# A change to a kernel

A Trainium2 kernel in Tile for eight cores. Each change is traced through the code before it is run; then its result is given, and at the end why.

## The inputs

From the reference program:

~~~python
kernel_name = 'mk_pixart_resid_d1_seqx_r4_3f8715'
~~~

The reference program's inputs, by name, type and shape, before any split over the cores:

~~~text
x: bfloat16 [16, 128, 256]
ctx_1024: bfloat16 [16, 128, 256]
condB_tau: bfloat16 [16]
fside_BxS2_0: bfloat16 [16, 128]
L0_xcond_Wq: bfloat16 [256, 256]
L0_xcond_bq: bfloat16 [256]
L0_xcond_Wk: bfloat16 [256, 256]
L0_xcond_bk: bfloat16 [256]
L0_xcond_Wv: bfloat16 [256, 256]
L0_xcond_bv: bfloat16 [256]
L0_xcond_Wo: bfloat16 [256, 256]
L0_xcond_bo: bfloat16 [256]
L0_ffn_W1: bfloat16 [8, 256, 1024]
L0_ffn_b1: bfloat16 [8, 1024]
L0_ffn_W2: bfloat16 [8, 1024, 256]
L0_ffn_b2: bfloat16 [8, 256]
L0_ffn_Wr: bfloat16 [256, 8]
L0_ffn_br: bfloat16 [8]
~~~

## The kernel

This version passes the check below.

~~~python
import concourse.bass as bass
from concourse import mybir
from concourse.libnrt import PhysicalAddress, get_dma_mask_from_physical, logical_to_physical_core_id
BF = mybir.dt.bfloat16
F32 = mybir.dt.float32
F16 = mybir.dt.float16
I32 = mybir.dt.int32
U32 = mybir.dt.uint32
AF = mybir.ActivationFunctionType
OP = mybir.AluOpType
AX = mybir.AxisListType
ET = mybir.EngineType
def input_shard_spec():
    c = ("core_a", "core_b", "hbm")
    return {
        "x": (c, None, None),
        "ctx_1024": (c, None, None),
        "condB_tau": (c,),
        "fside_BxS2_0": (c, None),
    }
def kernel(tc, ins, outs):
    nc = tc.nc
    with (
        tc.sbuf_pool(name="const", bufs=1) as cp,
        tc.sbuf_pool(name="work", bufs=2) as wp,
        tc.tile_pool(name="ps", bufs=1, space=bass.MemoryType.PSUM) as pp,
        tc.manual_schedule(engines={ET.PE, ET.DVE, ET.Activation, ET.Pool, ET.SP}),
    ):
        body(tc, nc, ins, outs[0], cp, wp, pp)
def body(tc, nc, ins, out, cp, wp, pp):
    nbuf = {"A": 2, "B": 3, "C": 2, "D": 1}
    def psum(tag, shape, dt=F32):
        return pp.tile(shape, dt, name="ps" + tag, tag=tag, bufs=nbuf[tag])
    def sb(name, shape, dt=BF):
        return cp.tile(shape, dt, name=name)
    vcopy = nc.vector.tensor_copy
    acopy = nc.scalar.copy
    mm = nc.tensor.matmul
    def zero(eng, ap):
        eng.memset(ap.bitcast(U32), 0)
    x, ctx = sb("x", [128, 2, 256]), sb("ctx", [128, 2, 256])
    W = {n: sb("W" + n, [128, 2, 256]) for n in "qkvo"}
    def loadw(eng, n):
        eng.dma_start(out=W[n][:], in_=ins["L0_xcond_W" + n][:, :].rearrange("(t p) i -> p t i", p=128))
    ones = sb("ones", [128, 128])
    nc.gpsimd.memset(ones[:], 1.0)
    ident = sb("ident", [128, 128])
    nc.gpsimd.affine_select(out=ident[:], in_=ones[:], pattern=[[1, 128]], compare_op=OP.is_equal, fill=0.0, base=0, channel_multiplier=-1)
    warm = sb("warm", [128, 512])
    zero(nc.vector, warm[:])
    aug = sb("aug", [128, 2, 16, 32])
    augr = sb("augr", [128, 2, 2, 128])
    dl = sb("dl", [2, 2, 128])
    bop = sb("bop", [128, 256])
    zero(nc.gpsimd, aug[:])
    zero(nc.vector, dl[:])
    zero(nc.vector, bop[:])
    tau = sb("tau", [128, 2])
    bvb = sb("bvb", [128, 256])
    nc.sync.dma_start(out=x[:], in_=ins["x"][:, :, :].rearrange("b s d -> s b d"))
    nc.scalar.dma_start(out=ctx[:], in_=ins["ctx_1024"][:, :, :].rearrange("b s d -> s b d"))
    loadw(nc.sync, "k")
    nc.scalar.preload_act_table_set("natural_log_exp_and_others")
    loadw(nc.sync, "q")
    nc.sync.dma_start(out=tau[:], in_=ins["condB_tau"][:].unsqueeze(0).broadcast_to([128, 2]))
    nc.sync.dma_start(out=dl[1:2], in_=ins["fside_BxS2_0"][:, :].unsqueeze(0))
    nc.sync.dma_start(out=aug[0:1, 0, :, 0:16], in_=ins["L0_xcond_bq"][:].rearrange("(o h c) -> o h c", o=1, c=16))
    nc.sync.dma_start(out=aug[0:1, 1, :, 0:16], in_=ins["L0_xcond_bk"][:].rearrange("(o h c) -> o h c", o=1, c=16))
    loadw(nc.sync, "v")
    nc.sync.dma_start(out=bvb[:], in_=ins["L0_xcond_bv"][:].unsqueeze(0).broadcast_to([128, 256]))
    loadw(nc.sync, "o")
    nc.sync.dma_start(out=bop[0:1, :], in_=ins["L0_xcond_bo"][:].unsqueeze(0))
    wkT = sb("wkT", [128, 2, 16, 32])
    wqT = sb("wqT", [128, 2, 16, 32])
    zero(nc.vector, augr[:])
    nc.vector.memset(augr[0:2], 1.0)
    eps = sb("eps", [128, 1], F32)
    nc.vector.memset(eps[:], 1e-5)
    nc.gpsimd.memset(aug[0:2, :, :, 16:17], 1.0)
    nc.gpsimd.memset(aug[0:1, :, :, 16:17], 0.0)
    zero(nc.gpsimd, wkT[:])
    zero(nc.gpsimd, wqT[:])
    nc.gpsimd.tensor_scalar(augr[0:2, 1], dl[:], 0.25, None, OP.mult)
    nc.gpsimd.memset(augr[0:1, 1], 1.0)
    nc.gpsimd.tensor_scalar(augr[0:1, 0], tau[0:1, :].unsqueeze(2).broadcast_to([1, 2, 128]), 0.25, None, OP.mult)
    msp = sb("msp", [128, 8, 128])
    zero(nc.gpsimd, msp[:])
    nsel = sb("nsel", [128, 4, 128])
    nc.gpsimd.memset(nsel[:], -1.0)
    nc.gpsimd.affine_select(out=nsel[:], in_=nsel[:], pattern=[[1, 4], [0, 128]], compare_op=OP.is_equal, fill=0.0, base=0, channel_multiplier=-1)
    va = sb("va", [128, 2, 16, 17])
    for b in range(2):
        nc.gpsimd.memset(va[:, b, :, 16:17], 1.0)
    wr = sb("wr", [128, 2, 8])
    nc.gpsimd.dma_start(out=wr[:], in_=ins["L0_ffn_Wr"][:, :].rearrange("(t p) e -> p t e", p=128))
    brb = sb("brb", [128, 8])
    nc.gpsimd.dma_start(out=brb[:], in_=ins["L0_ffn_br"][:].unsqueeze(0).broadcast_to([128, 8]))
    b1r = sb("b1r", [128, 128])
    zero(nc.gpsimd, b1r[64:128])
    nc.gpsimd.dma_start(out=b1r[0:64], in_=ins["L0_ffn_b1"][:, :].rearrange("e (j p) -> (e j) p", p=128))
    b2 = sb("b2", [8, 256])
    nc.gpsimd.dma_start(out=b2[:], in_=ins["L0_ffn_b2"][:, :])
    land = [sb(f"land{b}", [128, 7, 256]) for b in range(2)]
    w1, w2 = [], []
    for e in range(8):
        a = sb(f"w1_{e}", [128, 2, 1024])
        nc.sync.dma_start(out=a[:], in_=ins["L0_ffn_W1"][e].rearrange("(k p) n -> p k n", p=128))
        w1.append(a)
        b = sb(f"w2_{e}", [128, 8, 256])
        nc.sync.dma_start(out=b[:], in_=ins["L0_ffn_W2"][e].rearrange("(j p) d -> p j d", p=128))
        w2.append(b)
    def const_regs(eng, vals):
        r = {}
        for v in vals:
            r[v] = eng.alloc_register(f"c{v}")
            eng.reg_mov(r[v], v)
        return r
    cT = const_regs(nc.tensor, (1, 2, 256))
    cA = const_regs(nc.scalar, (1, 2, 256))
    cV = const_regs(nc.vector, (1, 2, 256))
    pw_ = psum("C", [128, 512])
    for i in range(6):
        mm(pw_[:], lhsT=warm[:, 0:128], rhs=warm[:], start=True, stop=True)
    mv1 = sb("mv1", [128, 2, 2], F32)
    lv1 = sb("lv1", [128, 2], F32)
    rs1 = sb("rs1", [128, 2], F32)
    rt1 = sb("rt1", [128, 2], F32)
    xs = sb("xs", [128, 2, 256])
    for b in range(2):
        st = wp.tile([128, 6], F32, name="st")
        nc.vector.bn_stats(st[:], x[:, b, :])
        nc.vector.bn_aggr(mv1[:, b, :], st[:])
    nc.scalar.activation(lv1[:], mv1[:, :, 1], AF.Ln, bias=eps[:])
    nc.scalar.activation(rs1[:], lv1[:], AF.Exp, scale=-0.5)
    ctxT, xsT = sb("ctxT", [128, 2, 256]), sb("xsT", [128, 2, 256])
    wvT, woT = sb("wvT", [128, 2, 256]), sb("woT", [128, 2, 256])
    def transp(src, tag):
        ps = psum(tag, [128, 2, 256], BF)
        for kt in range(2):
            for t in range(2):
                nc.tensor.transpose(ps[:, kt, t * 128 : (t + 1) * 128], src[:, t, kt * 128 : (kt + 1) * 128], ident[:])
        return ps
    def pad(dst, ps, cpy):
        for kt in range(2):
            cpy(out=dst[:, kt, :, 0:16], in_=ps[:, kt, :].rearrange("p (h c) -> p h c", c=16))
    p_ctx = transp(ctx, "A")
    p_wk = transp(W["k"], "B")
    p_wq = transp(W["q"], "B")
    vcopy(out=ctxT[:], in_=p_ctx[:])
    pad(wkT, p_wk, acopy)
    nc.vector.scalar_tensor_tensor(rt1[:], rs1[:], 0.25, tau[:], OP.mult, OP.mult)
    for b in range(2):
        nc.vector.tensor_scalar(xs[:, b, :], x[:, b, :], mv1[:, b, 0:1], rt1[:, b : b + 1], OP.subtract, OP.mult)
    pad(wqT, p_wq, acopy)
    qt, kt_ = sb("qt", [128, 4, 256]), sb("kt", [128, 4, 256])
    def proj(i, wT, src, dst, o2, tag, cpy):
        ps = psum(tag, [128, 2, 256])
        for o in range(2):
            sl = slice((o2 * 2 + o) * 4, (o2 * 2 + o) * 4 + 4)
            mm(ps[:, o, :], lhsT=aug[:, i, sl, :], rhs=augr[:, i], start=True, stop=False)
            for k in range(2):
                mm(ps[:, o, :], lhsT=wT[:, k, sl, :], rhs=src[:, k, :], start=False, stop=(k == 1))
        cpy(out=dst[:, o2 * 2 : o2 * 2 + 2, :], in_=ps[:])
    p_wv = transp(W["v"], "A")
    proj(1, wkT, ctxT, kt_, 0, "B", acopy)
    p_xs = transp(xs, "D")
    vcopy(out=xsT[:], in_=p_xs[:])
    proj(1, wkT, ctxT, kt_, 1, "B", vcopy)
    acopy(out=wvT[:], in_=p_wv[:])
    proj(0, wqT, xsT, qt, 0, "B", vcopy)
    proj(0, wqT, xsT, qt, 1, "B", acopy)
    for t in land:
        zero(nc.gpsimd, t[:])
    tri = sb("tri", [128, 128])
    nc.gpsimd.affine_select(out=tri[:], in_=ones[:], pattern=[[1, 128]], compare_op=OP.is_ge, fill=0.0, base=0, channel_multiplier=-1)
    iota8 = sb("iota8", [128, 8], F32)
    nc.gpsimd.iota(iota8[:], pattern=[[1, 8]], base=0, channel_multiplier=0, allow_small_or_imprecise_dtypes=True)
    iota256 = sb("iota256", [128, 256])
    nc.gpsimd.iota(iota256[:], pattern=[[1, 256]], base=1, channel_multiplier=0, allow_small_or_imprecise_dtypes=True)
    iota512 = sb("iota512", [128, 512], F16)
    nc.gpsimd.iota(iota512[:], pattern=[[1, 512]], base=1, channel_multiplier=0, allow_small_or_imprecise_dtypes=True)
    row0 = sb("row0", [128, 128])
    zero(nc.gpsimd, row0[:])
    nc.gpsimd.memset(row0[0:1], 1.0)
    o256 = sb("o256", [128, 128])
    nc.gpsimd.memset(o256[:], 1.0 / 256.0)
    groups = [(b, j) for b in range(2) for j in range(4)]
    S, T, PO, PT, MT = {}, {}, {}, {}, {}
    def score(g, tag, l, r, dct):
        b, j = groups[g]
        ps = psum(tag, [128, 4, 128])
        rows = slice(32 * j, 32 * j + 32)
        tb = slice(b * 128, b * 128 + 128)
        for o in range(4):
            mm(ps[:, o, :], lhsT=l[rows, o, tb], rhs=r[rows, o, tb], start=(o == 0), stop=(o == 3), skip_group_check=True)
        dct[g] = ps
    def scores(g):
        score(g, "B", qt, kt_, S)
    def scoresT(g):
        score(g, "A", kt_, qt, T)
    def rowmax(g):
        with nc.allow_low_precision(reason="row max in bf16"):
            nc.vector.tensor_reduce(out=msp[:, g, 0:4], in_=S[g][:], axis=AX.X, op=OP.max)
    def turnmax(g):
        ps = psum("D", [128, 128])
        mm(ps[:], lhsT=msp[:, g, :], rhs=ident[:], start=True, stop=True)
        mt = wp.tile([128, 128], BF, name="mt", bufs=2)
        acopy(out=mt[:], in_=ps[:])
        MT[g] = mt
    def submax(g):
        for o in range(4):
            mm(T[g][:, o, :], lhsT=nsel[:, o, :], rhs=MT[g][:], start=False, stop=True, skip_group_check=True)
        pt = wp.tile([128, 4, 128], BF, name="pt", bufs=3)
        nc.scalar.activation(pt[:], T[g][:], AF.Exp)
        PT[g] = pt
    def pv(g):
        b, j = groups[g]
        if j == 0:
            PO[b] = psum("C", [128, 16, 17])
        for o in range(4):
            h = o * 4 + j
            mm(PO[b][:, h, :], lhsT=PT[g][:, o, :], rhs=va[:, b, h, :], start=True, stop=True)
    x2 = sb("x2", [128, 2, 256], F32)
    x2T = sb("x2T", [128, 2, 2, 128], F32)
    mv2 = sb("mv2", [128, 2, 2], F32)
    lv2 = sb("lv2", [128, 2], F32)
    rs2 = sb("rs2", [128, 2], F32)
    xl = sb("xl", [128, 2, 256])
    lg = sb("lg", [128, 2, 8], F32)
    mx = sb("mx", [128, 2, 8], F32)
    ix = sb("ix", [128, 2, 8], U32)
    AT, PR, PX = {}, {}, {}
    ATT = {}
    def norm(b):
        po = PO[b]
        rec = wp.tile([128, 16], F32, name="rec")
        nc.vector.reciprocal(rec[:], po[:, :, 16])
        at = wp.tile([128, 256], BF, name="at")
        nc.vector.tensor_tensor(at[:].rearrange("p (h c) -> p h c", c=16), po[:, :, 0:16], rec[:].unsqueeze(2).broadcast_to([128, 16, 16]), OP.mult)
        pt_ = psum("D", [128, 2, 128], BF)
        for k in range(2):
            nc.tensor.transpose(pt_[:, k, :], at[:, k * 128 : k * 128 + 128], ident[:])
        AT[b] = pt_
    def outproj0(b):
        pr = psum("A", [128, 256])
        mm(pr[:], lhsT=row0[:], rhs=bop[:], start=True, stop=False)
        mm(pr[:], lhsT=ident[:], rhs=x[:, b, :], start=False, stop=False)
        PR[b] = pr
    def turn(b):
        atT = wp.tile([128, 2, 128], BF, name="atT")
        vcopy(out=atT[:], in_=AT[b][:])
        ATT[b] = atT
    def outproj(b):
        for k in range(2):
            mm(PR[b][:], lhsT=ATT[b][:, k, :], rhs=woT[:, k, :], start=False, stop=(k == 1))
    def wide(b):
        px = psum("B", [128, 2, 128])
        for d in range(2):
            ds_ = slice(d * 128, d * 128 + 128)
            mm(px[:, d, :], lhsT=bop[:, ds_], rhs=row0[:], start=True, stop=False)
            mm(px[:, d, :], lhsT=x[:, b, ds_], rhs=ident[:], start=False, stop=False)
            for k in range(2):
                mm(px[:, d, :], lhsT=woT[:, k, ds_], rhs=ATT[b][:, k, :], start=False, stop=(k == 1))
        acopy(out=x2T[:, b], in_=px[:])
    def stats2(b):
        st = wp.tile([128, 6], F32, name="st")
        nc.vector.bn_stats(st[:], PR[b][:])
        nc.vector.bn_aggr(mv2[:, b, :], st[:])
        nc.scalar.activation(lv2[:, b : b + 1], mv2[:, b, 1:2], AF.Ln, bias=eps[:])
        nc.scalar.activation(rs2[:, b : b + 1], lv2[:, b : b + 1], AF.Exp, scale=-0.5)
    def logits_mm(b):
        pl = psum("B", [128, 8])
        for k in range(2):
            mm(pl[:], lhsT=x2T[:, b, k, :], rhs=wrc[:, k, :], start=(k == 0), stop=(k == 1))
        return pl
    def logits(b, pl):
        nc.vector.scalar_tensor_tensor(lg[:, b, :], pl[:], rs2[:, b : b + 1], brb[:], OP.mult, OP.add)
        nc.vector.max(mx[:, b, :], lg[:, b, :])
        nc.vector.max_index(ix[:, b, :], mx[:, b, :], lg[:, b, :])
    def ln2(b):
        nc.vector.tensor_scalar(xl[:, b, :], PR[b][:], mv2[:, b, 0:1], rs2[:, b : b + 1], OP.subtract, OP.mult)
    for b in range(2):
        ps = psum("C", [128, 256])
        for k in range(2):
            mm(ps[:], lhsT=ctxT[:, k, b * 128 : b * 128 + 128], rhs=wvT[:, k, :], start=(k == 0), stop=(k == 1))
        nc.vector.tensor_tensor(va[:, b, :, 0:16], ps[:].rearrange("p (h c) -> p h c", c=16), bvb[:].rearrange("p (h c) -> p h c", c=16), OP.add)
    for g in range(3):
        scores(g)
    scoresT(0)
    rowmax(0)
    p_wo = transp(W["o"], "A")
    turnmax(0)
    pm = psum("D", [128, 2, 8])
    for k in range(2):
        mm(pm[:, 0, :], lhsT=o256[:], rhs=wr[:, k, :], start=(k == 0), stop=(k == 1))
    wrc = sb("wrc", [128, 2, 8], F32)
    nc.vector.tensor_tensor(wrc[:], wr[:], pm[:, 0:1, :].broadcast_to([128, 2, 8]), OP.subtract)
    pb = psum("C", [128, 2, 8], BF)
    for k in range(2):
        nc.tensor.transpose(pb[:, k, :], b2[:, k * 128 : k * 128 + 128], ident[0:8, 0:8])
    b2T = sb("b2T", [128, 2, 8], F32)
    acopy(out=b2T[:], in_=pb[:])
    rowmax(1)
    for g in range(8):
        if g + 2 < 8:
            rowmax(g + 2)
        if g + 1 < 8:
            turnmax(g + 1)
        submax(g)
        if g == 0:
            acopy(out=woT[:], in_=p_wo[:])
        if g == 7:
            norm(0)
        if g >= 1:
            pv(g - 1)
        if g + 1 < 8:
            scoresT(g + 1)
        if g + 3 < 8:
            scores(g + 3)
    pv(7)
    outproj0(0)
    turn(0)
    outproj(0)
    norm(1)
    stats2(0)
    wide(0)
    outproj0(1)
    turn(1)
    outproj(1)
    wide(1)
    pl0 = logits_mm(0)
    stats2(1)
    pl1 = logits_mm(1)
    logits(0, pl0)
    ln2(0)
    logits(1, pl1)
    for b in range(2):
        acopy(out=x2[:, b, :], in_=PR[b][:])
    pwarm = psum("C", [128, 512])
    for i in range(2):
        mm(pwarm[:], lhsT=warm[:, 0:128], rhs=warm[:], start=True, stop=True)
    hot = sb("hot", [128, 2, 2, 2, 8])
    hs = sb("hs", [128, 2, 2, 8])
    io_b = iota8[:].unsqueeze(1).unsqueeze(1).broadcast_to([128, 2, 2, 8])
    ix_b = ix[:, :, 0:2].unsqueeze(3).broadcast_to([128, 2, 2, 8])
    nc.vector.tensor_tensor(hot[:, :, :, 0, :], io_b, ix_b, OP.is_equal)
    nc.vector.tensor_tensor(hs[:, :, 0], hot[:, :, 0, 0], hot[:, :, 1, 0], OP.add)
    ln2(1)
    nc.vector.tensor_tensor(hot[:, :, :, 1, :], io_b, ix_b, OP.is_gt)
    dd = sb("dd", [128, 2], F32)
    nc.vector.tensor_tensor(dd[:], mx[:, :, 1], mx[:, :, 0], OP.subtract)
    ex = sb("ex", [128, 2], F32)
    nc.scalar.activation(ex[:], dd[:], AF.Exp)
    junk = sb("junk", [128, 1], F32)
    nc.scalar.activation(junk[:], eps[:], AF.Gelu_apprx_tanh)
    pc = psum("B", [128, 4, 8])
    mm(pc[:, 2, :], lhsT=ones[:], rhs=hs[:, 0, 0], start=True, stop=False)
    mm(pc[:, 2, :], lhsT=ones[:], rhs=hs[:, 1, 0], start=False, stop=True)
    mm(pc[:, 0, :], lhsT=tri[:], rhs=hs[:, 0, 0], start=True, stop=True)
    mm(pc[:, 1, :], lhsT=tri[:], rhs=hs[:, 1, 0], start=True, stop=False)
    mm(pc[:, 1, :], lhsT=ones[:], rhs=hs[:, 0, 0], start=False, stop=True)
    ci = sb("ci", [1, 16], I32)
    nc.vector.tensor_scalar(ci[:, 0:8], pc[0:1, 2, :], 1.0, None, OP.max)
    posm = sb("posm", [128, 2, 8], F32)
    nc.vector.tensor_tensor(posm[:], pc[:, 0:2, :], hs[:, :, 0, :], OP.mult)
    why = "counts and prefix sums of 256 tokens' two experts each"
    def load(engs, lo, hi, mn, mxv):
        _, v = nc.values_load_multi_w_load_instructions(
            ci[0:1, lo:hi], engines=engs, min_val=mn, max_val=mxv, skip_runtime_bounds_check_because=why)
        return v
    for i in range(3):
        mm(pwarm[:], lhsT=warm[:, 0:128], rhs=warm[:], start=True, stop=True)
    cnt = load([ET.PE, ET.Activation], 0, 8, 1, 256)
    t1 = [nc.tensor.shape_register(3 * e) for e in range(8)]
    tb_ = [nc.tensor.shape_register(3 * e + 1) for e in range(8)]
    t2 = [nc.tensor.shape_register(3 * e + 2) for e in range(8)]
    a2 = [nc.scalar.shape_register(e) for e in range(8)]
    v1 = [nc.vector.shape_register(2 * e) for e in range(8)]
    v2 = [nc.vector.shape_register(2 * e + 1) for e in range(8)]
    def s1(c, n):
        return [(c[1], n), (c[1], c[1]), (c[1], c[1]), (c[1], c[1])]
    def s2(c, n):
        return [(c[1], n), (c[256], c[2]), (c[1], c[1]), (c[1], c[1])]
    def sbc(c, n):
        return [(0, n), (c[1], c[2]), (c[1], c[1]), (c[1], c[1])]
    pgm = sb("pgm", [128, 8, 2, 256])
    def onehot(e, engs):
        for b, eng in enumerate(engs):
            eng.tensor_scalar(pgm[:, e, b, :], iota256[:], posm[:, b, e : e + 1], None, OP.is_equal)
    yb = [sb(f"yb{i}", [128, 2, 256]) for i in range(2)]
    for t in yb:
        zero(nc.gpsimd, t[:])
    ys = sb("ys", [128, 2, 768])
    XG, H = {}, {}
    def gather(e):
        nc.tensor.move_shape([t1[e], tb_[e], t2[e]], [s1(cT, cnt[e]), sbc(cT, cnt[e]), s2(cT, cnt[e])])
        px = psum("A", [128, 2, 256])
        for k in range(2):
            for b in range(2):
                mm(px[:, k, :].shape_from_register(t1[e]), lhsT=xl[:, b, k * 128 : k * 128 + 128],
                   rhs=pgm[:, e, b, :].shape_from_register(t1[e]), start=(b == 0), stop=(b == 1))
        nc.vector.move_shape([v1[e], v2[e]], [s1(cV, cntV[e]), s2(cV, cntV[e])])
        xg = wp.tile([128, 2, 256], BF, name="xg", bufs=3)
        vcopy(out=xg[:].shape_from_register(v2[e]), in_=px[:].shape_from_register(v2[e]))
        XG[e] = xg
    def mlp1(e):
        nc.scalar.move_shape([a2[e]], [s2(cA, cnt[e])])
        h = wp.tile([128, 8, 256], BF, name="h")
        xg = XG[e]
        for j2 in range(4):
            ps = psum("BBBD"[j2], [128, 2, 256])
            c = e * 8 + j2 * 2
            mm(ps[:].shape_from_register(t2[e]), lhsT=b1r[:],
               rhs=ident[:, c : c + 2].unsqueeze(2).broadcast_to([128, 2, 256]).shape_from_register(tb_[e]),
               start=True, stop=False, skip_group_check=True)
            for jj in range(2):
                j = j2 * 2 + jj
                for k in range(2):
                    mm(ps[:, jj, :].shape_from_register(t1[e]), lhsT=w1[e][:, k, j * 128 : j * 128 + 128],
                       rhs=xg[:, k, :].shape_from_register(t1[e]), start=False, stop=(k == 1), skip_group_check=True)
            nc.scalar.activation(h[:, j2 * 2 : j2 * 2 + 2, :].shape_from_register(a2[e]), ps[:].shape_from_register(a2[e]), AF.Gelu_apprx_tanh)
        H[e] = h
    def mlp2(e):
        py = psum("C", [128, 2, 256])
        h = H[e]
        for dt in range(2):
            for j in range(8):
                mm(py[:, dt, :].shape_from_register(t1[e]), lhsT=w2[e][:, j, dt * 128 : dt * 128 + 128],
                   rhs=h[:, j, :].shape_from_register(t1[e]), start=(j == 0), stop=(j == 7))
        for dt in range(2):
            nc.vector.tensor_scalar(yb[e % 2][:, dt, :].shape_from_register(v1[e]), py[:, dt, :].shape_from_register(v1[e]), b2T[:, dt, e : e + 1], None, OP.add)
        vcopy(out=ys[:, :, bass.ds(off[e], 256)], in_=yb[e % 2][:])
    wts = sb("wts", [128, 2, 2], F32)
    pw = sb("pw", [128, 2, 512])
    sw = sb("sw", [128, 4, 2, 128])
    def weights():
        cpos = sb("cpos", [128, 2, 8], F32)
        nc.vector.tensor_tensor(cpos[:], pc[:, 0:2, 0:8], offs[:].unsqueeze(1).broadcast_to([128, 2, 8]), OP.add)
        sp4 = sb("sp4", [128, 2, 2, 8], F32)
        nc.vector.tensor_tensor(sp4[:], hot[:, :, :, 0, :], cpos[:].unsqueeze(2).broadcast_to([128, 2, 2, 8]), OP.mult)
        sp = sb("sp", [128, 2, 2], F32)
        nc.vector.tensor_reduce(out=sp[:], in_=sp4[:], axis=AX.X, op=OP.add)
        nc.vector.tensor_scalar(dd[:], ex[:], 1.0, None, OP.add)
        nc.vector.reciprocal(wts[:, :, 0], dd[:])
        nc.vector.tensor_tensor(wts[:, :, 1], ex[:], wts[:, :, 0], OP.mult)
        return sp
    def weighted(b, sp):
        pa_ = wp.tile([128, 512], BF, name="pwa")
        pb_ = wp.tile([128, 512], BF, name="pwb")
        nc.vector.tensor_scalar(pa_[:], iota512[:], sp[:, b, 0:1], wts[:, b, 0:1], OP.is_equal, OP.mult)
        nc.vector.tensor_scalar(pb_[:], iota512[:], sp[:, b, 1:2], wts[:, b, 1:2], OP.is_equal, OP.mult)
        nc.vector.tensor_tensor(pw[:, b, :], pa_[:], pb_[:], OP.add)
    def turn_weights(c2):
        pt2 = psum("A", [128, 2, 2, 128], BF)
        for c in range(2):
            for b in range(2):
                i = c2 * 2 + c
                nc.tensor.transpose(pt2[:, c, b, :], pw[:, b, i * 128 : i * 128 + 128], ident[:])
        vcopy(out=sw[:, c2 * 2 : c2 * 2 + 2], in_=pt2[:])
    VV, VP = (nc.vector, nc.vector), (nc.vector, nc.gpsimd)
    onehot(0, VV)
    onehot(1, VV)
    cntV = load([ET.DVE], 0, 8, 1, 256)
    gather(0)
    nc.vector.tensor_tensor(hs[:, :, 1], hot[:, :, 0, 1], hot[:, :, 1, 1], OP.add)
    for b in range(2):
        mm(pc[:, 3, :], lhsT=ones[:], rhs=hs[:, b, 1], start=(b == 0), stop=(b == 1))
    gather(1)
    vcopy(out=ci[:, 8:16], in_=pc[0:1, 3, :])
    offs = sb("offs", [128, 8], F32)
    vcopy(out=offs[:], in_=pc[:, 3, :])
    sp = weights()
    off = load([ET.DVE], 8, 16, 0, 512)
    onehot(2, VP)
    mlp1(0)
    for e in range(1, 8):
        if e < 7:
            gather(e + 1)
        if e < 6:
            onehot(e + 2, VP)
        mlp1(e)
        if e in (2, 3):
            weighted(e - 2, sp)
        if e in (5, 6):
            turn_weights(e - 5)
        mlp2(e - 1)
    mlp2(7)
    yr = sb("yr", [128, 4, 256])
    for c2 in range(2):
        pt2 = psum("AB"[c2], [128, 2, 2, 128], BF)
        for c in range(2):
            for dt in range(2):
                i = c2 * 2 + c
                nc.tensor.transpose(pt2[:, c, dt, :], ys[:, dt, i * 128 : i * 128 + 128], ident[:])
        (vcopy if c2 else acopy)(out=yr[:, c2 * 2 : c2 * 2 + 2], in_=pt2[:].rearrange("p c t f -> p c (t f)"))
    ob = [sb(f"ob{b}", [128, 256]) for b in range(2)]
    for b in range(2):
        po = psum("C", [128, 256])
        for c in range(4):
            mm(po[:], lhsT=sw[:, c, b, :], rhs=yr[:, c, :], start=(c == 0), stop=(c == 3))
        nc.vector.tensor_tensor(ob[b][:], po[:], x2[:, b, :], OP.add)
    with tc.collective(replica_groups=[list(range(8))], shared_outs=[t[:] for t in land], sems=2) as cc:
        for arm in tc.SwitchCoreId([ET.Pool]):
            rank = arm.logical % 8
            phys = [logical_to_physical_core_id(arm.logical - rank + r, arm.node_id_4, trn_type="TRN2") for r in range(8)]
            if rank == 0:
                cc.wait_entry_barrier(synchronizes=[t[:] for t in land])
                total = sum(bin(get_dma_mask_from_physical(phys[r], phys[0])).count("1") for r in range(1, 8))
                for b in range(2):
                    cc.wait_inc(cc.sems[b], total, acquire=[land[b][:]])
            else:
                pa = PhysicalAddress.from_phys(phys[0], node_id=arm.node_id_4)
                mask = get_dma_mask_from_physical(phys[rank], phys[0])
                for b in range(2):
                    cc.remote_dma(land[b][:, rank - 1, :], ob[b][:], remote_sem=cc.sems[b], pid=pa.pnc, routing_id=pa.rid, dma_engine_mask=mask)
    od = out[:, :, :].rearrange("(r b) s d -> b s r d", b=2)
    for b in range(2):
        nc.sync.dma_start(out=od[b, :, 0, :], in_=ob[b][:])
    for b in range(2):
        nc.sync.dma_start(out=od[b, :, 1:8, :], in_=land[b][:])
~~~

## The check

Each version is built for the chip and then run in the instruction-level simulator with its race detector on. The run must end, and the outputs must be finite and agree with the reference within bounds. A version can fail by a data race, a semaphore race, a deadlock, NaN or inf, wrong values, a read of memory that it has not written, or a refusal by the build. The simulator fills memory that was never written with NaN and refuses most reads of bytes that still belong to an earlier tile. Tile gives a tile its slot at its first write; tiles of one tag take their slots in the order in which the code first writes them, while other ready work may be reordered; a deadlock over slots is found when the kernel is built.

## Change 1, to the kernel above

~~~diff
--- before.py
+++ after.py
@@ -28,7 +28,7 @@
     ):
         body(tc, nc, ins, outs[0], cp, wp, pp)
 def body(tc, nc, ins, out, cp, wp, pp):
-    nbuf = {"A": 2, "B": 3, "C": 2, "D": 1}
+    nbuf = {"A": 3, "B": 3, "C": 2}
     def psum(tag, shape, dt=F32):
         return pp.tile(shape, dt, name="ps" + tag, tag=tag, bufs=nbuf[tag])
     def sb(name, shape, dt=BF):
@@ -52,9 +52,8 @@
     augr = sb("augr", [128, 2, 2, 128])
     dl = sb("dl", [2, 2, 128])
     bop = sb("bop", [128, 256])
-    zero(nc.gpsimd, aug[:])
-    zero(nc.vector, dl[:])
-    zero(nc.vector, bop[:])
+    nc.vector.memset(dl[:], 4.0)
+    zero(nc.vector, aug[:])
     tau = sb("tau", [128, 2])
     bvb = sb("bvb", [128, 256])
     nc.sync.dma_start(out=x[:], in_=ins["x"][:, :, :].rearrange("b s d -> s b d"))
@@ -64,8 +63,8 @@
     loadw(nc.sync, "q")
     nc.sync.dma_start(out=tau[:], in_=ins["condB_tau"][:].unsqueeze(0).broadcast_to([128, 2]))
     nc.sync.dma_start(out=dl[1:2], in_=ins["fside_BxS2_0"][:, :].unsqueeze(0))
+    nc.sync.dma_start(out=aug[0:1, 1, :, 0:16], in_=ins["L0_xcond_bk"][:].rearrange("(o h c) -> o h c", o=1, c=16))
     nc.sync.dma_start(out=aug[0:1, 0, :, 0:16], in_=ins["L0_xcond_bq"][:].rearrange("(o h c) -> o h c", o=1, c=16))
-    nc.sync.dma_start(out=aug[0:1, 1, :, 0:16], in_=ins["L0_xcond_bk"][:].rearrange("(o h c) -> o h c", o=1, c=16))
     loadw(nc.sync, "v")
     nc.sync.dma_start(out=bvb[:], in_=ins["L0_xcond_bv"][:].unsqueeze(0).broadcast_to([128, 256]))
     loadw(nc.sync, "o")
@@ -74,32 +73,33 @@
     wqT = sb("wqT", [128, 2, 16, 32])
     zero(nc.vector, augr[:])
     nc.vector.memset(augr[0:2], 1.0)
+    zero(nc.vector, bop[:])
     eps = sb("eps", [128, 1], F32)
     nc.vector.memset(eps[:], 1e-5)
-    nc.gpsimd.memset(aug[0:2, :, :, 16:17], 1.0)
-    nc.gpsimd.memset(aug[0:1, :, :, 16:17], 0.0)
-    zero(nc.gpsimd, wkT[:])
-    zero(nc.gpsimd, wqT[:])
-    nc.gpsimd.tensor_scalar(augr[0:2, 1], dl[:], 0.25, None, OP.mult)
-    nc.gpsimd.memset(augr[0:1, 1], 1.0)
-    nc.gpsimd.tensor_scalar(augr[0:1, 0], tau[0:1, :].unsqueeze(2).broadcast_to([1, 2, 128]), 0.25, None, OP.mult)
-    msp = sb("msp", [128, 8, 128])
-    zero(nc.gpsimd, msp[:])
-    nsel = sb("nsel", [128, 4, 128])
-    nc.gpsimd.memset(nsel[:], -1.0)
-    nc.gpsimd.affine_select(out=nsel[:], in_=nsel[:], pattern=[[1, 4], [0, 128]], compare_op=OP.is_equal, fill=0.0, base=0, channel_multiplier=-1)
-    va = sb("va", [128, 2, 16, 17])
-    for b in range(2):
-        nc.gpsimd.memset(va[:, b, :, 16:17], 1.0)
+    nc.vector.memset(aug[0:2, :, :, 16:17], 1.0)
+    nc.vector.memset(aug[0:1, :, :, 16:17], 0.0)
     wr = sb("wr", [128, 2, 8])
     nc.gpsimd.dma_start(out=wr[:], in_=ins["L0_ffn_Wr"][:, :].rearrange("(t p) e -> p t e", p=128))
     brb = sb("brb", [128, 8])
     nc.gpsimd.dma_start(out=brb[:], in_=ins["L0_ffn_br"][:].unsqueeze(0).broadcast_to([128, 8]))
     b1r = sb("b1r", [128, 128])
-    zero(nc.gpsimd, b1r[64:128])
+    zero(nc.gpsimd, wkT[:])
+    zero(nc.gpsimd, wqT[:])
     nc.gpsimd.dma_start(out=b1r[0:64], in_=ins["L0_ffn_b1"][:, :].rearrange("e (j p) -> (e j) p", p=128))
     b2 = sb("b2", [8, 256])
     nc.gpsimd.dma_start(out=b2[:], in_=ins["L0_ffn_b2"][:, :])
+    zero(nc.gpsimd, b1r[64:128])
+    msp = sb("msp", [128, 8, 128])
+    zero(nc.gpsimd, msp[:])
+    va = sb("va", [128, 2, 16, 17])
+    for b in range(2):
+        nc.gpsimd.memset(va[:, b, :, 16:17], 1.0)
+    nones = sb("nones", [128, 4, 128])
+    nc.gpsimd.memset(nones[:], -1.0)
+    nsel = sb("nsel", [128, 4, 128])
+    for j in range(4):
+        r = slice(32 * j, 32 * j + 32)
+        nc.gpsimd.affine_select(out=nsel[r], in_=nones[r], pattern=[[1, 4], [0, 128]], compare_op=OP.is_equal, fill=0.0, base=0, channel_multiplier=-1)
     land = [sb(f"land{b}", [128, 7, 256]) for b in range(2)]
     w1, w2 = [], []
     for e in range(8):
@@ -147,11 +147,13 @@
     p_wk = transp(W["k"], "B")
     p_wq = transp(W["q"], "B")
     vcopy(out=ctxT[:], in_=p_ctx[:])
+    nc.scalar.activation(augr[0:2, 1], dl[:], AF.Copy, scale=0.25)
     pad(wkT, p_wk, acopy)
     nc.vector.scalar_tensor_tensor(rt1[:], rs1[:], 0.25, tau[:], OP.mult, OP.mult)
     for b in range(2):
         nc.vector.tensor_scalar(xs[:, b, :], x[:, b, :], mv1[:, b, 0:1], rt1[:, b : b + 1], OP.subtract, OP.mult)
     pad(wqT, p_wq, acopy)
+    nc.scalar.activation(augr[0:1, 0], tau[0:1, :].unsqueeze(2).broadcast_to([1, 2, 128]), AF.Copy, scale=0.25)
     qt, kt_ = sb("qt", [128, 4, 256]), sb("kt", [128, 4, 256])
     def proj(i, wT, src, dst, o2, tag, cpy):
         ps = psum(tag, [128, 2, 256])
@@ -163,14 +165,14 @@
         cpy(out=dst[:, o2 * 2 : o2 * 2 + 2, :], in_=ps[:])
     p_wv = transp(W["v"], "A")
     proj(1, wkT, ctxT, kt_, 0, "B", acopy)
-    p_xs = transp(xs, "D")
+    p_xs = transp(xs, "A")
     vcopy(out=xsT[:], in_=p_xs[:])
     proj(1, wkT, ctxT, kt_, 1, "B", vcopy)
-    acopy(out=wvT[:], in_=p_wv[:])
+    vcopy(out=wvT[:], in_=p_wv[:])
     proj(0, wqT, xsT, qt, 0, "B", vcopy)
     proj(0, wqT, xsT, qt, 1, "B", acopy)
-    for t in land:
-        zero(nc.gpsimd, t[:])
+    p_wo = transp(W["o"], "A")
+    acopy(out=woT[:], in_=p_wo[:])
     tri = sb("tri", [128, 128])
     nc.gpsimd.affine_select(out=tri[:], in_=ones[:], pattern=[[1, 128]], compare_op=OP.is_ge, fill=0.0, base=0, channel_multiplier=-1)
     iota8 = sb("iota8", [128, 8], F32)
@@ -186,40 +188,55 @@
     nc.gpsimd.memset(o256[:], 1.0 / 256.0)
     groups = [(b, j) for b in range(2) for j in range(4)]
     S, T, PO, PT, MT = {}, {}, {}, {}, {}
-    def score(g, tag, l, r, dct):
+    def scores(dsts):
+        tiles = []
+        for g, tag in dsts:
+            ps = psum(tag, [128, 4, 128])
+            (T if tag == "A" else S)[g] = ps
+            tiles.append(ps)
+        for o in range(4):
+            for (g, tag), ps in zip(dsts, tiles):
+                b, j = groups[g]
+                l, r = (kt_, qt) if tag == "A" else (qt, kt_)
+                rows = slice(32 * j, 32 * j + 32)
+                tb = slice(b * 128, b * 128 + 128)
+                mm(ps[:, o, :], lhsT=l[rows, o, tb], rhs=r[rows, o, tb], start=(o == 0), stop=(o == 3), skip_group_check=True)
+    def rowmax(g):
+        j = groups[g][1]
+        with nc.allow_low_precision(reason="row max in bf16"):
+            nc.vector.tensor_reduce(out=msp[:, g, 32 * j : 32 * j + 4], in_=S[g][:], axis=AX.X, op=OP.max)
+    def turnmax(g):
         b, j = groups[g]
-        ps = psum(tag, [128, 4, 128])
-        rows = slice(32 * j, 32 * j + 32)
-        tb = slice(b * 128, b * 128 + 128)
+        ps = PO[1 - b][:, 272:400]
+        r = slice(32 * j, 32 * j + 32)
+        mm(ps, lhsT=msp[:, g, :], rhs=ident[:], start=True, stop=True)
+        mt = wp.tile([128, 128], BF, name="mt", bufs=2)
+        acopy(out=mt[r, :], in_=ps[r, :])
+        MT[g] = mt
+    def submax(g, more):
+        tiles = []
+        for g2, tag in more:
+            ps = psum(tag, [128, 4, 128])
+            (T if tag == "A" else S)[g2] = ps
+            tiles.append(ps)
+        j = groups[g][1]
+        r = slice(32 * j, 32 * j + 32)
         for o in range(4):
-            mm(ps[:, o, :], lhsT=l[rows, o, tb], rhs=r[rows, o, tb], start=(o == 0), stop=(o == 3), skip_group_check=True)
-        dct[g] = ps
-    def scores(g):
-        score(g, "B", qt, kt_, S)
-    def scoresT(g):
-        score(g, "A", kt_, qt, T)
-    def rowmax(g):
-        with nc.allow_low_precision(reason="row max in bf16"):
-            nc.vector.tensor_reduce(out=msp[:, g, 0:4], in_=S[g][:], axis=AX.X, op=OP.max)
-    def turnmax(g):
-        ps = psum("D", [128, 128])
-        mm(ps[:], lhsT=msp[:, g, :], rhs=ident[:], start=True, stop=True)
-        mt = wp.tile([128, 128], BF, name="mt", bufs=2)
-        acopy(out=mt[:], in_=ps[:])
-        MT[g] = mt
-    def submax(g):
-        for o in range(4):
-            mm(T[g][:, o, :], lhsT=nsel[:, o, :], rhs=MT[g][:], start=False, stop=True, skip_group_check=True)
+            mm(T[g][:, o, :], lhsT=nsel[r, o, :], rhs=MT[g][r, :], start=False, stop=True, skip_group_check=True)
+            for (g2, tag), ps in zip(more, tiles):
+                b2_, j2 = groups[g2]
+                l, rr = (kt_, qt) if tag == "A" else (qt, kt_)
+                rows = slice(32 * j2, 32 * j2 + 32)
+                tb = slice(b2_ * 128, b2_ * 128 + 128)
+                mm(ps[:, o, :], lhsT=l[rows, o, tb], rhs=rr[rows, o, tb], start=(o == 0), stop=(o == 3), skip_group_check=True)
         pt = wp.tile([128, 4, 128], BF, name="pt", bufs=3)
         nc.scalar.activation(pt[:], T[g][:], AF.Exp)
         PT[g] = pt
     def pv(g):
         b, j = groups[g]
-        if j == 0:
-            PO[b] = psum("C", [128, 16, 17])
         for o in range(4):
             h = o * 4 + j
-            mm(PO[b][:, h, :], lhsT=PT[g][:, o, :], rhs=va[:, b, h, :], start=True, stop=True)
+            mm(PO[b][:, h * 17 : h * 17 + 17], lhsT=PT[g][:, o, :], rhs=va[:, b, h, :], start=True, stop=True)
     x2 = sb("x2", [128, 2, 256], F32)
     x2T = sb("x2T", [128, 2, 2, 128], F32)
     mv2 = sb("mv2", [128, 2, 2], F32)
@@ -232,12 +249,12 @@
     AT, PR, PX = {}, {}, {}
     ATT = {}
     def norm(b):
-        po = PO[b]
+        po = PO[b][:, 0:272].rearrange("p (h c) -> p h c", c=17)
         rec = wp.tile([128, 16], F32, name="rec")
         nc.vector.reciprocal(rec[:], po[:, :, 16])
         at = wp.tile([128, 256], BF, name="at")
         nc.vector.tensor_tensor(at[:].rearrange("p (h c) -> p h c", c=16), po[:, :, 0:16], rec[:].unsqueeze(2).broadcast_to([128, 16, 16]), OP.mult)
-        pt_ = psum("D", [128, 2, 128], BF)
+        pt_ = psum("B", [128, 2, 128], BF)
         for k in range(2):
             nc.tensor.transpose(pt_[:, k, :], at[:, k * 128 : k * 128 + 128], ident[:])
         AT[b] = pt_
@@ -284,39 +301,38 @@
         for k in range(2):
             mm(ps[:], lhsT=ctxT[:, k, b * 128 : b * 128 + 128], rhs=wvT[:, k, :], start=(k == 0), stop=(k == 1))
         nc.vector.tensor_tensor(va[:, b, :, 0:16], ps[:].rearrange("p (h c) -> p h c", c=16), bvb[:].rearrange("p (h c) -> p h c", c=16), OP.add)
-    for g in range(3):
-        scores(g)
-    scoresT(0)
-    rowmax(0)
-    p_wo = transp(W["o"], "A")
-    turnmax(0)
-    pm = psum("D", [128, 2, 8])
+    pm = psum("A", [128, 2, 8])
     for k in range(2):
         mm(pm[:, 0, :], lhsT=o256[:], rhs=wr[:, k, :], start=(k == 0), stop=(k == 1))
     wrc = sb("wrc", [128, 2, 8], F32)
     nc.vector.tensor_tensor(wrc[:], wr[:], pm[:, 0:1, :].broadcast_to([128, 2, 8]), OP.subtract)
-    pb = psum("C", [128, 2, 8], BF)
+    pb = psum("A", [128, 2, 8], BF)
     for k in range(2):
         nc.tensor.transpose(pb[:, k, :], b2[:, k * 128 : k * 128 + 128], ident[0:8, 0:8])
     b2T = sb("b2T", [128, 2, 8], F32)
     acopy(out=b2T[:], in_=pb[:])
+    for b in range(2):
+        PO[b] = psum("C", [128, 512])
+    scores([(0, "B"), (1, "B"), (2, "B")])
+    scores([(0, "A"), (1, "A")])
+    rowmax(0)
+    turnmax(0)
     rowmax(1)
     for g in range(8):
         if g + 2 < 8:
             rowmax(g + 2)
         if g + 1 < 8:
             turnmax(g + 1)
-        submax(g)
-        if g == 0:
-            acopy(out=woT[:], in_=p_wo[:])
+        more = []
+        if g + 2 < 8:
+            more.append((g + 2, "A"))
+        if g + 3 < 8:
+            more.append((g + 3, "B"))
+        submax(g, more)
         if g == 7:
             norm(0)
         if g >= 1:
             pv(g - 1)
-        if g + 1 < 8:
-            scoresT(g + 1)
-        if g + 3 < 8:
-            scores(g + 3)
     pv(7)
     outproj0(0)
     turn(0)
@@ -408,7 +424,7 @@
         h = wp.tile([128, 8, 256], BF, name="h")
         xg = XG[e]
         for j2 in range(4):
-            ps = psum("BBBD"[j2], [128, 2, 256])
+            ps = psum("BBBA"[j2], [128, 2, 256])
             c = e * 8 + j2 * 2
             mm(ps[:].shape_from_register(t2[e]), lhsT=b1r[:],
                rhs=ident[:, c : c + 2].unsqueeze(2).broadcast_to([128, 2, 256]).shape_from_register(tb_[e]),
~~~

### Trace

1. The diff in order.
- `nbuf`: PSUM tags become A3, B3, C2, and D is gone.
- `dl` is filled with 4.0, `aug` is zeroed on Vector, and the early `zero(nc.vector, bop[:])` is removed.
- The bq and bk loads swap places.
- `zero(nc.vector, bop[:])` returns after the `augr` memset. The `aug` column-16 memsets move to Vector. The three Pool writes of `augr` go. `nones` is added, and `nsel` is built per quadrant.
- Two ScalarE `AF.Copy` writes of `augr` are added.
- `p_xs` moves to A, the `wvT` copy moves to Vector, and `p_wo`/`woT` move forward. `for t in land: zero(nc.gpsimd, t[:])` is removed.
- Scores, row max, turn, subtraction and `pv` are rewritten, with the turn placed in columns 272:400 of `PO[1 - b]`.
- `norm` takes B, `pm` and `pb` take A, and the loop passes `more` to `submax`. MLP tags become "BBBA".

2. Banks: 3 + 3 + 2 = 8. The Trainium skill's PSUM page gives 8 banks of 2 KiB per partition, and `PO` at 512 fp32 is exactly one. Closed.

3. Does `augr` keep its values? Row 0 of `dl` is 4.0, and 4.0 × 0.25 = 1.0, which replaces the removed memset. Row 1 is the loaded value × 0.25. `augr[0:1, 0]` is tau × 0.25, and `augr[1, 0]` stays 1.0 from `nc.vector.memset(augr[0:2], 1.0)`. The shapes [2,2,128]→[2,128] per partition and [1,2,128] match. Both writes precede `proj` in the code. Closed.

4. Is `aug` overwritten after its loads? Its zero stands before both DMAs. The later memsets touch column 16 only, while the DMAs touch 0:16. Closed. For `b1r`, the zero covers rows 64:128 and the DMA rows 0:64, which are disjoint.

5. Is `bop` overwritten? The line `nc.sync.dma_start(out=bop[0:1, :], in_=ins["L0_xcond_bo"]...)` is unchanged and stands after `loadw(nc.sync, "o")`, before `wkT = sb(...)`. The re-added `zero(nc.vector, bop[:])` comes later, after `nc.vector.memset(augr[0:2], 1.0)`. The tracked write-after-write order is DMA first, zero second. All rows, row 0 included, end as zero. `outproj0` then adds `row0` × zeros and `wide` does likewise, so the output bias bo is lost from `x2`, its statistics and the router logits. This is a wrong-value fault wherever bo is non-zero. The values drawn by `setup_float32` are not printed.

6. `nsel`: for j = 1 the select works on partitions 32..63 with o − p = 0, where p counts from the operand's start. That gives −1 at partition 32 + o for o = 0..3. `rowmax` writes `msp[:, g, 32j : 32j + 4]`, so after the turn row 32j + o holds the max of head o. `submax` contracts `nsel[r]` with `MT[g][r]`, and only rows `r` of `mt` are copied or read. `nones` is written in full before the selects. Closed.

7. Accumulation bits in `T[g]`: `start=(o == 0)` clears the bank, and o = 1..3 overwrite clear columns. `submax` with `start=False` then adds. The interleaved matmuls go to other tiles, hence other banks, so they clear nothing in `T[g]`. The score and the subtraction for g both use row tile j, so two row tiles never meet within one `T[g]`. Closed by `rows` and `r` being the same slice.

8. Does the turn inside `PO[1 - b]` damage the PV results? `turnmax(4)` runs in iteration 3 and writes `PO[0][:, 272:400]` with start=True. That clears bits over the bank but, by the Trainium skill's PSUM page, not the data. Each `pv` matmul is a complete group with start and stop, so no partial sum is lost. ScalarE's copy and PE's `pv` share the bank within one tensor, and bank-level dependencies serialize them. `norm(0)` at g = 7 reads columns 0:272, all 16 × 17 of which were written by `pv(0..3)`. Closed.

9. Slots in the loop. S0..S2 fill B, and T0 and T1 take two of A. At g = 0, T2 takes the third A slot and S3 needs S0, read by `rowmax(0)`. At g = 1, T3 needs T0, released by the Exp of `submax(0)`, and S4 needs S1, read before the loop. At g = 4, T6 needs T3, released at g = 3, and S7 needs S4, read at g = 2. At g = 7 `more` is empty, and AT0 takes B after S5 was read at g = 3. The first C writes are `turnmax(0)` into PO[1], then `pv(0)` into PO[0]. The last two C tiles before them were consumed by the `va` adds. No cycle.

10. Slots later. AT0 is freed by `turn(0)`, AT1 by `turn(1)`, and px0 and px1 by ScalarE copies. pl0 and pl1 are freed by `logits`. `pc` holds one B until `weights()`, which precedes `mlp1(0)`. PR0 and PR1 hold two A slots until `ln2` and the `x2` copies, which stand before `gather(0)`. The fourth MLP tile in A is freed by its Gelu. Closed.

11. `p_wo` is the fourth A transpose tile after p_ctx, p_wv and p_xs. p_ctx is already copied to `ctxT`, and `woT` is written long before `outproj`. `pm` and `pb` follow in A and are consumed at once. Closed.

12. Who writes `land` now? The declaration stays, and the removed Pool loop was the only local write. In the collective, rank 0 only waits. Ranks 1 to 7 send `cc.remote_dma(land[b][:, rank - 1, :], ob[b][:], ...)` to rank 0, addressed by `phys[0]`. On rank 0, slots 0..6 are all filled: rank 1 gives slot 0 and rank 7 gives slot 6.

13. What do the other cores hold? No transfer targets ranks 1..7. Yet the final loop is outside the `SwitchCoreId` arms: `nc.sync.dma_start(out=od[b, :, 1:8, :], in_=land[b][:])` runs on every core. On seven cores it reads 2 × 7 × 256 bf16 per partition that nobody wrote. Naming `land` in `shared_outs` may give dependencies, but no printed line moves bytes there. Zeros formerly came from the deleted loop; now the simulator's NaN fill is read and copied to `out`. This meets the check's stated failure, a read of unwritten memory, on every schedule.

14. Weighing. The `land` read depends on no drawn value and is met during the run. The NaN it carries into the outputs of cores 1..7 is the same fault seen one step later. The lost bo shows only when values are compared, and needs a bo large enough for the bounds. If only core 0's output is examined and unwritten source bytes in a DMA pass unremarked, the bo loss decides instead. The forecast is a failure by reading never-written `land`, with wrong values as the runner-up.

Verdict before the run: it reads memory that it has not written, or goes out of bounds (chance of passing: 9 in 100).

### Result

The version read memory that it had not written, or went out of bounds.

~~~text
concourse.bass_interp.WorkerFailure: Worker process crashed during simulation: 6 (exit code 1)
Worker 6 raised RuntimeError: Attempt to read data for sbuf tensor land0_170 (id: 32) accessed memory that's uninitialized
~~~

## Trying a fix

Step 13 found it: worker 6 read tensor land0_170 (id: 32), `land[0]`, in the final store. The deleted zeroing returns for both buffers, behind the `o256` memset. Step 5's separate slip, `bop` zeroed after its load, is mended by loading after the zero.

~~~diff
--- before.py
+++ after.py
@@ -69,5 +69,4 @@
     nc.sync.dma_start(out=bvb[:], in_=ins["L0_xcond_bv"][:].unsqueeze(0).broadcast_to([128, 256]))
     loadw(nc.sync, "o")
-    nc.sync.dma_start(out=bop[0:1, :], in_=ins["L0_xcond_bo"][:].unsqueeze(0))
     wkT = sb("wkT", [128, 2, 16, 32])
     wqT = sb("wqT", [128, 2, 16, 32])
@@ -75,4 +74,5 @@
     nc.vector.memset(augr[0:2], 1.0)
     zero(nc.vector, bop[:])
+    nc.sync.dma_start(out=bop[0:1, :], in_=ins["L0_xcond_bo"][:].unsqueeze(0))
     eps = sb("eps", [128, 1], F32)
     nc.vector.memset(eps[:], 1e-5)
@@ -187,4 +187,6 @@
     o256 = sb("o256", [128, 128])
     nc.gpsimd.memset(o256[:], 1.0 / 256.0)
+    for t in land:
+        zero(nc.gpsimd, t[:])
     groups = [(b, j) for b in range(2) for j in range(4)]
     S, T, PO, PT, MT = {}, {}, {}, {}, {}
~~~

Every core now writes both `land` buffers before the final stores, and the entry barrier names them, so the zeros precede remote writes on rank 0. Row 0 of `bop` keeps the output bias, and the load keeps its place in the SP order. No space is added. The remaining risk is a numerical or race fault in the rewritten attention that the first error hid; steps 6 to 8 argue against one. Chance of passing: 88 in 100.

The patched version passed the check.

The run confirms that the patched version meets the check; it was not run on a chip. The returned memsets cure the read. They give up the change's removal of that Pool work, and the `bo` load now waits for the Vector zero. Neither hunk ran alone, so the `bop` hunk rests on the code. On rank 0 the zeros are more than the final store needs, since the seven senders fill every slot.

## Why change 1 failed

The rule comes from the check: no version may read memory that it has not written, and for `land` it has to hold on each core by itself. `cc.wait_inc` in rank 0's arm makes later uses there wait for a count and puts no bytes into another core's SBUF. Before the change, the Pool zeroing loop after the q projections protected the final stores.

On a chip the same DMA would copy stale SBUF bytes into `out` rows on seven cores (not run). The code settles that; whether those rows are compared is not printed.

The trace in hindsight. The forecast was right, and steps 12 and 13 decided it.

One statement is false. Step 13 says the NaN fill "is read and copied to `out`", and step 14 repeats it as "The NaN it carries into the outputs". The simulator refused the read itself. This also closes step 14's doubt about whether a DMA source is checked.

Step 5's `bop` loss is shown by neither run: the first ended before any values were compared, and the patched version loads the bias after the zero. Step 6 assumed that p counts from the operand's start; the patched version keeps those selects and passes, which agrees with it.

To carry over. When a change drops the zeroing of a buffer that remote cores fill, list per core who writes it and who reads it: a receive on one rank does not cover a read that every rank performs after the join.
